# A change to a kernel

A Trainium2 kernel in raw Bass. Each change is traced through the code before it is run; then its result is given, and at the end why.

## The inputs

From the reference program:

~~~python
kernel_name = 'mk_xattn_seq_d4_seqx_r8_4c3444'
~~~

The reference program's inputs, by name, type and shape:

~~~text
x: float32 [8, 128, 256]
ctx_2048: float32 [8, 128, 256]
mask_BxS2_ik0: int32 [8, 128]
mask_BxS2_bf1: bool [8, 128]
mask_Bx1x2048_bf1: bool [8, 1, 256]
L0_xattn_Wqkv0: float32 [3072, 128]
L0_xattn_Wqkv1: float32 [3072, 128]
L0_xattn_Winj0: float32 [3072, 128]
L0_xattn_Winj1: float32 [3072, 128]
L0_xattn_Wo: float32 [128, 1024]
L0_xattn_bo: float32 [128]
L0_xattn_r_w_bias: float32 [16, 64]
L1_xattn_q_w: float32 [256, 256]
L1_xattn_q_b: float32 [256]
L1_xattn_kv_w: float32 [256, 512]
L1_xattn_kv_b: float32 [512]
L1_xattn_out_w: float32 [256, 256]
L1_xattn_out_b: float32 [256]
L1_xattn_postnorm_w: float32 [256]
L1_xattn_mlp_w1: float32 [256, 1024]
L1_xattn_mlp_b1: float32 [1024]
L1_xattn_mlp_w2: float32 [1024, 256]
L1_xattn_mlp_b2: float32 [256]
L2_xattn_ln1_w: float32 [256]
L2_xattn_ln1_b: float32 [256]
L2_xattn_q_w: float32 [256, 256]
L2_xattn_q_b: float32 [256]
L2_xattn_k_w: float32 [256, 256]
L2_xattn_k_b: float32 [256]
L2_xattn_v_w: float32 [256, 256]
L2_xattn_v_b: float32 [256]
L2_xattn_cproj_w: float32 [256, 256]
L2_xattn_cproj_b: float32 [256]
L2_xattn_ln2_w: float32 [256]
L2_xattn_ln2_b: float32 [256]
L2_xattn_fc_w: float32 [256, 1024]
L2_xattn_fc_b: float32 [1024]
L2_xattn_proj_w: float32 [1024, 256]
L2_xattn_proj_b: float32 [256]
L3_xattn_Wq: float32 [128, 128]
L3_xattn_bq: float32 [128]
L3_xattn_Wk: float32 [128, 128]
L3_xattn_bk: float32 [128]
L3_xattn_Wv: float32 [128, 128]
L3_xattn_bv: float32 [128]
~~~

## The kernel

This version passes the check below. Parts that the changes do not touch are left out, as marked.

~~~python
from contextlib import ExitStack
import concourse.bass as bass
from concourse import mybir
from concourse.alu_op_type import AluOpType as ALU
F32 = mybir.dt.float32
BF16 = mybir.dt.bfloat16
I32 = mybir.dt.int32
U8 = mybir.dt.uint8
ACT = mybir.ActivationFunctionType
AX_X = mybir.AxisListType.X
P = 128
B = 8
D = 256
NH = 16
HG = 4
NG = NH // HG
NEG = -(2.0 ** 100)
GELU_C = 0.7978845608028654
# ... lines 19 to 25 stand in the diff
for _name, _n in (("vb1", D), ("ob1", D), ("b2", D), ("vb2", D),
                  ("cb", D), ("pb", D), ("bv", P)):
    ROWS[_name] = (sum(n for _, n in ROWS.values()), _n)
NROWS = sum(n for _, n in ROWS.values())
# ... lines 30 to 36 stand in the diff
DEN_AT = {0: 2, 1: 5}
MX_UNITS = [(0, g, u) for g in range(NG) for u in [*range(STEPS[0]), "T"]]
# ... lines 39 to 49 left out
PROJ = [f"qp{i}" for i in range(4)] + [f"kp{i}" for i in range(4)] + [f"vp{i}" for i in range(4)]
BODY = ["wo", "kp0", "kp1", "kp2", "q1", "k1", "v1", "v1c", "qp0", "o1", "vp0", "oT", "vp1", "m0", "m1", "k2",
# ... lines 52 to 63 stand in the diff
    with ExitStack() as stack:
        def sb(name, shape, dt=F32):
            return stack.enter_context(nc.sbuf_tensor(name, shape, dt))
        def ps(name):
            return stack.enter_context(nc.psum_tensor(name, [P, 512], F32))
        def sem(name):
            return stack.enter_context(nc.semaphore(name))
        MXP = stack.enter_context(nc.psum_tensor("MX", [P, 2, 512], F32))
        MX = [MXP[:, i, :] for i in range(2)]
        SC = [ps(f"SC{i}") for i in range(2)]
        PV = [ps(f"PV{i}") for i in range(2)]
        GP = [ps(f"GP{i}") for i in range(2)]
# ... lines 76 to 85 left out
        cols = sb("cols", [P, NCOLS])
# ... lines 87 to 102 stand in the diff
        zR = sb("zR", [P, D])
        uC = sb("uC", [P, D])
        hT = sb("hT", [P, 2, D])
# ... lines 106 to 119 stand in the diff
        K1 = sb("K1", [P, 2, D])
        K1b = sb("K1b", [P, 2, D], BF16)
        V1 = sb("V1", [P, 2, NH, 32])
        K2 = sb("K2", [P, 2, P])
        K2b = sb("K2b", [P, 2, P], BF16)
        V2 = sb("V2", [P, NH, 32])
        K3 = sb("K3", [P, D])
        K3b = sb("K3b", [P, D], BF16)
        V3 = V1
# ... lines 129 to 132 left out
        xa = sb("xa", [P, D])
# ... lines 134 to 136 left out
        x3 = x1
        stat = sb("stat", [P, 16])
        gate = sb("gate", [P, 3])
        half = sb("half", [P, 1])
        m1row = sb("m1row", [P, P], I32)
        m1col = sb("m1col", [P, 1], I32)
        m2row = sb("m2row", [P, P], U8)
        m2col = sb("m2col", [P, 1], U8)
        m3row = sb("m3row", [P, D], U8)
# ... lines 146 to 148 left out
        b3row = sb("b3row", [P, D], BF16)
        bcol = sb("bcol", [P, 5])
# ... lines 151 to 155 left out
        scratch = nc.dram_tensor("scratch", [P, NG, D], F32, kind="Internal").ap()
        def col(name, i=0):
            return cols[:, COLS[name][0] + i:COLS[name][0] + i + 1]
# ... lines 159 to 167 left out
        const_p, const_v = sem("const_p"), sem("const_v")
        mx_full = [sem(f"mx_full{i}") for i in range(2)]
        gp_full = [sem(f"gp_full{i}") for i in range(2)]
# ... lines 171 to 177 stand in the diff
             "Q0", "Qb", "K0", "V0", "A0", "x0", "x0T", "var0", "pow0", "latT", "lat", "hT", "qs",
             "Qx", "K1", "K1b", "V1", "K2",
             "K2b", "V2", "K3", "K3b", "v3", "V3", "Ax", "U3"))
        (s_res1, s_res2, s_xa, s_ssq, s_var, s_pow, s_xb, s_oT, s_X, s_sq, s_T, s_th, s_G, s_x1, s_x3) = (
            sem("s_" + n) for n in ("res1", "res2", "xa", "ssq", "var", "pow", "xb", "oT", "X", "sq", "T", "th",
                                    "G", "x1", "x3"))
        (s_msk, s_xm, s_nst, s_ninv, s_xn, s_v, s_std, s_o3) = (
            sem("s_" + n) for n in ("msk", "xm", "nst", "ninv", "xn", "v", "std", "o3"))
# ... lines 186 to 189 left out
        def is_last(b):
            return isinstance(b, int) and b == B - 1
        class Order:
# ... lines 193 to 197 left out
            def bank_taken(self, name):
# ... lines 199 to 206 left out
                tile, per_batch, count = TAKEN[name]
# ... lines 208 to 214 stand in the diff
        def mx_bank_taken(b, n):
            L, g, u = MX_UNITS[n - 2]
            k = b - 1 if n < 2 else b
            if u == "T":
                return nmT_ready, SHIFT_N * k + SHIFTS.index((L, g)) + 1
            if u in ("B0", "B1"):
                return s_A0, 4 * k + g + 1
            return mx_done, SC_N * k + SC_BASE[L] + g * STEPS[L] + u + 1
        def pv_bank_taken(b, m):
            k, m = (b - 1, m + PV_N - 2) if m < 2 else (b, m - 2)
            for i in range(4):
                if m == PV0_AT[i]:
                    return s_U0, 4 * k + i + 1
            for i in range(2):
                if m == DEN_AT[i]:
                    return s_R0, 2 * k + i + 1
            if m < PV_BASE[1]:
                return (s_hT, k + 1) if m == 6 else (s_lat, k + 1)
            if m < PV_BASE[3]:
                return s_Ax, 8 * k + m - PV_BASE[1] + 1
            return s_U3, 2 * k + m - PV_BASE[3] + 1
        def wait(eng, s, value):
            if isinstance(value, int) and value <= 0:
                return
            eng.wait_ge(s, value)
# ... lines 240 to 244 left out
            def wait(self, *waits):
                for s, v in waits:
                    wait(self.eng, s, v)
                wait(self.eng, self.s, self.b * self.per_batch + self.n)
                self.eng.tensor_tensor(self.scratch, half[:], half[:], ALU.add).then_inc(self.s, 1)
                self.n += 1
            def end(self):
                assert self.n == self.per_batch, self.n
        class Chain:
# ... lines 254 to 257 left out
            def step(self, instruction, apart=None):
                instruction.then_inc(self.s, 1)
                self.n += 1
                if apart is not None:
                    apart.wait((self.s, self.b * self.per_batch + self.n))
# ... lines 263 to 265 left out
                assert self.n == self.per_batch, self.n
# ... lines 267 to 280 stand in the diff
                    if g + 1 < NG:
                        pairs.setdefault(2 * g - 1, []).append((g + 1, 0))
                        pairs.setdefault(2 * g, []).append((g + 1, 2))
                return [pairs.get(k, []) for k in [*range(8), -1]]
            if L == 2:
                before[-1], before[0], before[1] = [(0, 0), (1, 0), (0, "T"), (2, 0)], [(3, 0)], [(2, "T")]
                return before
# ... lines 288 to 298 stand in the diff
                return units
            at = sum(count for m, count in EARLY.items() if m < n)
            return units[at:at + EARLY.get(n, 0)]
# ... lines 302 to 307 left out
        def _(sp):
# ... lines 309 to 372 left out
        def _(pe):
            def project(name, o, k):
# ... lines 375 to 380 left out
                if name[0] in "qk":
                    for c in range(2):
                        piece, at = divmod((2 * i + c + (8 if name[0] == "k" else 0)) * P, 512)
                        pe.wait_ge(ld_w0[piece], 16)
                        for s in range(2):
                            dst = GP[bank][:, c * D + s * P:c * D + s * P + P]
# ... lines 387 to 395 left out
                                   start=False, stop=True)
# ... lines 397 to 405 stand in the diff
                    if L == 0:
                        pe.wait_ge(s_K0, 4 * b + g + 1)
                def maxima_pair(g, u):
                    n = MX_UNITS.index((L, g, u))
                    for i in range(2):
                        wait(pe, *mx_bank_taken(b, n + i))
                    for s in range(2):
# ... lines 413 to 441 stand in the diff
                    n = MX_UNITS.index((L, g, "T"))
# ... lines 443 to 456 stand in the diff
                        shift_rows(g)
# ... lines 458 to 464 stand in the diff
                    g, i = divmod(k, 2)
                    n = 2 * k
                    if i == 0:
                        pe.wait_ge(nmT_ready, shifts(b, 0, g))
                    for r in range(2):
                        half = slice(64 * r, 64 * r + 64)
# ... lines 471 to 481 left out
                def pv(k):
                    m, i = divmod(k, 2)
                    bank = PV[PV0_AT[m] % 2]
                    pe.wait_ge(p_ready, SC_N * b + 2 * k + 2)
                    if i == 0:
                        wait(pe, *pv_bank_taken(b, PV0_AT[m]))
                    for kc in range(2):
                        for j in range(2):
                            h = 2 * k + j
                            mm = pe.matmul(bank[64 * j:64 * j + 64, i * D:i * D + D], V0[:, kc, h * 64:h * 64 + 64],
                                           Pr[:, h % 4, kc * D:kc * D + D], start=(kc == 0), stop=(kc == 1),
                                           skip_group_check=True)
                            if kc == 1:
                                mm.then_inc(pv_done, 1)
# ... lines 496 to 552 left out
                for m in (2, 3):
# ... lines 554 to 560 stand in the diff
                    heads, kc, w = unit_heads(L, g, u)
                    wait(pe, p_ready, SC_N * b + n - 1)
                    if u == 0:
                        pe.wait_ge(nmT_ready, shifts(b, L, g))
# ... lines 565 to 585 stand in the diff
                for g, u in order_of_maxima(L)[-1]:
# ... lines 587 to 590 left out
                for n, (g, u) in enumerate(units):
# ... lines 592 to 594 left out
                    if n == LAG[L]:
# ... lines 596 to 603 stand in the diff
                return maxima_pass(b, 0, lambda h: K0b[:, h // HG % 2, h // 2 % 2, :], None, [])
            def body(b):
                o = order_of(b)
                def fill(*names):
                    if not is_last(b):
                        for name in names:
                            project(name, o, b + 1)
# ... lines 611 to 708 left out
                fill("vp3")
# ... lines 710 to 724 stand in the diff
            pe.wait_ge(const_p, 3)
# ... lines 726 to 730 left out
        def _(act):
            def take(o, name):
                bank, n = o.at(name)
                act.wait_ge(gp_full[bank], n + 1)
                return GP[bank]
            def project(name, o):
                g = take(o, name)
                i = int(name[-1])
                if name[0] == "k":
                    act.activation(K0[:, 2 * i:2 * i + 2, :].rearrange("p c l -> p (c l)"), g[:], ACT.Copy)\
                        .then_inc(s_K0, 1)
                else:
                    s, w = divmod(i, 2)
# ... lines 744 to 775 stand in the diff
                act.wait_ge(s_xm, b + 1)
                for i, (src, func) in enumerate(((xm, ACT.Copy), (xm, ACT.Square), (m3, ACT.Copy))):
                    act.activation(junk3, src[:], func, accum_out=stat[:, 4 + i:5 + i]).then_inc(s_nst, 1)
                    act.wait_ge(s_nst, 3 * b + i + 1)
            def attention0(b):
# ... lines 781 to 784 left out
                for k in range(8):
# ... lines 786 to 790 left out
                    for n in (2 * k, 2 * k + 1):
# ... lines 792 to 795 left out
                        act.activation(Pr[:, n % 4, :], SC[n % 2][:], ACT.Exp, scale=0.125).then_inc(p_ready, 1)
                    if k == 0 and not is_first(b):
                        moments3(b - 1)
                    if k == 1:
                        cast(b, 0, 3)
# ... lines 801 to 807 stand in the diff
                    n += SC_BASE[L]
                    act.wait_ge(sc_full, SC_N * b + n + 1)
# ... lines 810 to 829 stand in the diff
                    filling()
                for n in range(NG * steps):
                    for g, u in order_of_maxima(L)[n]:
                        if u == "T":
                            shift_rows(b, L, g)
                    exp(n)
# ... lines 836 to 843 stand in the diff
                act.activation(C3[:, 3, :], C3[:, 1, :], ACT.Sqrt).then_inc(s_std, 1)
# ... lines 845 to 855 left out
            def body(b):
                o = order_of(b)
                def fill(*names):
                    if not is_last(b):
                        for name in names:
                            project(name, o)
# ... lines 862 to 908 left out
                def sums(i):
                    act.wait_ge(pv_done, SC_N * b + SC_BASE[3] + 8 * i + 8)
# ... lines 911 to 925 stand in the diff
            act.wait_ge(const_v, 2)
# ... lines 927 to 934 left out
        def _(dve):
            chain = Chain(dve, v_step, V_STEPS)
            apart = Apart(dve, gate[:, 1:2], v_apart, 11)
            def take(o, name):
                bank, n = o.at(name)
                dve.wait_ge(gp_full[bank], n + 1)
                return GP[bank]
            def project(name, o):
                g = take(o, name)
                i = int(name[-1])
                dve.tensor_tensor(Q0[:, 2 * i:2 * i + 2, :], g[:].rearrange("p (c l) -> p c l", c=2),
                                  colrange("rwb", 2 * i, 2 * i + 2).unsqueeze(2).to_broadcast([P, 2, D]), ALU.add)\
# ... lines 947 to 969 stand in the diff
                    dst = nm[:, g % 2, 0, a * u:a * u + a]
                dve.tensor_reduce(dst, MX[n % 2][:].rearrange("p (a k) -> p a k", a=a), AX_X, ALU.max,
                                  negate=True).then_inc(mx_done, 1)
# ... lines 973 to 986 left out
            def attention(b, L, after_step=None, amid=lambda: None):
                for g, u in order_of_maxima(L)[-1]:
                    if (g, u) == (0, "T"):
                        amid()
                    maxima(b, L, g, u)
                if after_step:
                    after_step(-1)
                for n in range(NG * STEPS[L]):
                    for unit in order_of_maxima(L)[n]:
                        maxima(b, L, *unit)
                    if after_step:
                        after_step(n)
# ... lines 999 to 1010 left out
            def quotient(b, L, g):
# ... lines 1012 to 1018 left out
                dve.tensor_tensor(Ax[:, g, :], bank, den, ALU.mult).then_inc(s_Ax, 1)
            def queries(b, o, L, bias):
                g = take(o, f"q{L}")
                n = bias[2] - bias[1]
# ... lines 1023 to 1029 stand in the diff
                    dve.tensor_tensor(
                        Q12[:, HG * i:HG * i + HG, :],
# ... lines 1032 to 1041 stand in the diff
                    h = slice(512 * i, 512 * i + 512)
                    dve.tensor_tensor(X[:, h].rearrange("p (f k) -> p f k", k=P),
# ... lines 1044 to 1070 left out
            def body(b):
# ... lines 1072 to 1074 left out
                def fill(*names):
                    if not is_last(b):
                        for name in names:
                            project(name, o)
# ... lines 1079 to 1136 left out
                dve.tensor_tensor(V3[:, :, :, 0:8], g[:, 0:D].rearrange("p (c h d) -> p c h d", c=2, d=8),
                                  row("bv").rearrange("p (h d) -> p h d", d=8).unsqueeze(1)
                                  .to_broadcast([P, 2, NH, 8]), ALU.add).then_inc(s_v3, 1)
                mlp(b, o, ("n0", "n1"), "fcb", 1)
                g = take(o, "w4")
# ... lines 1142 to 1168 stand in the diff
            dve.wait_ge(const_v, 1)
# ... lines 1170 to 1181 left out
        def _(pool):
# ... lines 1183 to 1218 left out
            def body(b):
# ... lines 1220 to 1229 left out
                    end3(b - 1)
# ... lines 1231 to 1237 stand in the diff
                pool.tensor_tensor(stat0[:, 18:20], stat0[:, 16:18], half[:].to_broadcast([P, 2]), ALU.pow)\
                    .then_inc(s_pow0, 1)
                pool.wait_ge(s_lat, b + 1)
                pool.tensor_tensor(res1[:], lat, row("ob1"), ALU.add).then_inc(s_res1, 1)
# ... lines 1242 to 1253 left out
                pool.tensor_tensor(res2[:], xa[:], row("pb"), ALU.add).then_inc(s_res2, 1)
                pool.wait_ge(s_x3, b + 1)
                pool.wait_ge(s_msk, N_MSK * (b + 1))
                pool.tensor_tensor(xm[:], x3[:], m3[:], ALU.mult).then_inc(s_xm, 1)
# ... lines 1258 to 1264 stand in the diff
            pool.wait_ge(const_p, 1)
# ... lines 1266 to 1273 left out
def launch_constants(np):
# ... lines 1275 to 1285 stand in the diff
    import concourse.bacc as bacc
    from concourse.bass_utils import run_bass_kernel_spmd
    a = {k: np.asarray(v) for k, v in inputs.items()}
    l1 = {k[9:]: v for k, v in a.items() if k.startswith("L1_")}
    l2 = {k[9:]: v for k, v in a.items() if k.startswith("L2_")}
# ... lines 1291 to 1294 left out
    def slots(w):
# ... lines 1296 to 1307 stand in the diff
            "pb": l2["proj_b"], "bv": a["L3_xattn_bv"]}
    ident, hmask, sel = launch_constants(np)
    arrays = {
# ... lines 1311 to 1317 left out
        "w1v": chunks(kv_w[:, :, 1]), "w1o": slots(l1["out_w"]),
# ... lines 1319 to 1325 stand in the diff
    }
# ... lines 1327 to 1334 left out
~~~

## The check

Each version is built for the chip and then run in the instruction-level simulator with its race detector on. The run must end, and the outputs must be finite and agree with the reference within bounds. A version can fail by a data race, a semaphore race, a deadlock, NaN or inf, wrong values, a read of memory that it has not written, or a refusal by the build. The simulator fills memory that was never written with NaN and refuses most reads of bytes that still belong to an earlier tile.

## Change 1, to the kernel above

~~~diff
--- before.py
+++ after.py
@@ -19,7 +19,7 @@
 GELU_A = 0.044715
 COLS = {}
 for _name, _n in (("bo", 1), ("rwb", 8), ("qb1", 2), ("kb1", 2), ("b1", 8), ("qb2", 2), ("kb2", 2),
-                  ("fcb", 8), ("bq", 1), ("bk", 1), ("pw", 2), ("ln1w", 2), ("ln1b", 2), ("ln2w", 2), ("ln2b", 2)):
+                  ("fcb", 8), ("bqm", 4), ("bq", 1), ("bk", 1), ("pw", 2), ("ln1w", 2), ("ln1b", 2), ("ln2w", 2), ("ln2b", 2)):
     COLS[_name] = (sum(n for _, n in COLS.values()), _n)
 NCOLS = sum(n for _, n in COLS.values())
 ROWS = {}
@@ -30,7 +30,7 @@
 STEPS = {0: 4, 1: 2, 2: 1, 3: 4}
 SC_BASE = {0: 0, 1: 16, 2: 24, 3: 28}
 SC_N = 44
-LAG = {1: 1, 2: 1, 3: 1}
+LAG = {1: 1, 2: 1}
 PV_BASE = {0: 0, 1: 8, 2: 12, 3: 16}
 PV_N = 18
 PV0_AT = {0: 0, 1: 1, 2: 3, 3: 4}
@@ -52,12 +52,12 @@
         "qp1", "w2", "kp3", "v2", "yT", "vp2", "q2", "qp2", "o2", "k3", "yT2", "v3", "n0", "n1", "vp3", "w4",
         "q3", "qp3"]
 LAST = [u for u in BODY if u not in PROJ]
-TAKEN = {"wo": ("x0", 1, 1), "q1": ("qs", 3, 1), "k1": ("K1", 1, 1), "v1": ("V1", 2, 1), "v1c": ("V1", 2, 2),
+TAKEN = {"wo": ("x0", 1, 1), "q1": ("qs", 2, 1), "k1": ("K1", 1, 1), "v1": ("V1", 2, 1), "v1c": ("V1", 2, 2),
          "o1": ("xa", 2, 1), "oT": ("oT", 3, 1),
          "m0": ("X", 4, 1), "m1": ("X", 4, 2), "k2": ("K2", 1, 1), "w2": ("x1", 1, 1), "yT": ("oT", 3, 2),
-         "q2": ("qs", 3, 2), "v2": ("V2", 1, 1), "o2": ("xa", 2, 2), "k3": ("K3", 1, 1),
+         "q2": ("qs", 2, 2), "v2": ("V2", 1, 1), "o2": ("xa", 2, 2), "k3": ("K3", 1, 1),
          "yT2": ("oT", 3, 3), "n0": ("X", 4, 3), "n1": ("X", 4, 4), "v3": ("v3", 1, 1), "w4": ("x3", 1, 1),
-         "q3": ("qs", 3, 3)}
+         "q3": ("Q3", 3, 3)}
 TAKEN.update({u: ({"q": "Q0", "k": "K0", "v": "V0"}[u[0]], 4, int(u[-1]) + 1) for u in PROJ})
 def build(nc, z_in, ctxT_in, ctx_in, mask1, mask2, mask3, w0, wo, w1qk, w1v, w1o, w1a, w1b,
           w2qkv, w2o, w2a, w2b, w3, cols_in, rows_in, ident_in, hmask_in, sel_in, out):
@@ -87,16 +87,17 @@
         rows = sb("rows", [P, NROWS])
         ident = sb("ident", [P, P])
         identb = sb("identb", [P, P], BF16)
-        hmask = sb("hmask", [P, 8 + 16 + 128])
-        spread = hmask[:, 24:152].rearrange("p (i c) -> p i c", i=2)
-        sel = sb("sel", [P, 2 * HG, P], BF16)
+        hmask = sb("hmask", [P, 8 + 4 + 128])
+        spread = hmask[:, 12:140].rearrange("p (i c) -> p i c", i=2)
+        sel = sb("sel", [P, 2 * HG + 2, P], BF16)
+        sel3 = sel[:, 2 * HG:2 * HG + 2, :]
         sums2 = sb("sums2", [P, 2, 32])
         stat0 = sb("stat0", [P, 20])
         work = sb("work", [P, 3 * HG * D])
-        sel32 = work[:, 0:2 * HG * P].rearrange("p (h k) -> p h k", k=P)
+        sel32 = work[:, 0:(2 * HG + 2) * P].rearrange("p (h k) -> p h k", k=P)
         A0 = work[:, 0:8 * D].rearrange("p (c l) -> p c l", l=D)
         Q12 = work[:, 0:NH * P].rearrange("p (h l) -> p h l", l=P)
-        Q3 = work[:].rearrange("p (h l) -> p h l", l=D)
+        Q3 = work[:, 8 * D:12 * D].rearrange("p (t l) -> p t l", l=D)
         X, T, G = (work[:, 1024 * i:1024 * i + 1024] for i in range(3))
         zP = sb("zP", [P, D])
         uP = sb("uP", [P, D])
@@ -106,14 +107,17 @@
         Q0 = sb("Q0", [P, 8, D])
         K0 = sb("K0", [P, 8, D])
         K0b = sb("K0b", [P, 2, 2, D], BF16)
-        Qb = sb("Qb", [P, 2, HG, D], BF16)
+        Qb = sb("Qb", [P, 2, 2 * D], BF16)
+        Q3b = sb("Q3b", [P, 4, D], BF16)
         V0 = sb("V0", [P, 2, 1024])
         Pr = sb("Pr", [P, 4, 512])
         Psum = sb("Psum", [P, 4, 512])
         nm = sb("nm", [P, 2, 2, HG], BF16)
-        nmT = sb("nmT", [P, 2, D], BF16)
+        nmT = sb("nmT", [P, 2, P], BF16)
         nm0 = sb("nm0", [P, 2, 2, P], BF16)
         nmT0 = sb("nmT0", [P, 2, D], BF16)
+        nm3 = sb("nm3", [P, 2, 2, P], BF16)
+        nmT3 = sb("nmT3", [P, 2, D], BF16)
         U3 = sb("U3", [P, NG, D])
         x0, lat, junk, rec = (U3[:, i, :] for i in range(4))
         qs = sb("qs", [P, D])
@@ -171,7 +175,7 @@
         sc_full, pv_done, den_done = sem("sc_full"), sem("pv_done"), sem("den_done")
         mx_done, nmT_ready, p_ready, ps_ready = (
             sem(n) for n in ("mx_done", "nmT_ready", "p_ready", "ps_ready"))
-        s_U0, s_R0, s_c3 = sem("s_U0"), sem("s_R0"), sem("s_c3")
+        s_U0, s_R0, s_c3, s_Q3, s_Q3b = (sem("s_" + n) for n in ("U0", "R0", "c3", "Q3", "Q3b"))
         (s_Q0, s_Qb, s_K0, s_V0, s_A0, s_x0, s_x0T, s_var0, s_pow0, s_latT, s_lat, s_hT, s_qs,
          s_Qx, s_K1, s_K1b, s_V1, s_K2,
          s_K2b, s_V2, s_K3, s_K3b, s_v3, s_V3, s_Ax, s_U3) = (sem("s_" + n) for n in (
@@ -208,7 +212,7 @@
                 return by_tile[tile], per_batch * k + count
         by_tile = {"x0": s_x0,  "qs": s_qs, "K1": s_K1, "V1": s_V1,
                    "xa": s_xa, "oT": s_oT, "X": s_X, "K2": s_K2, "x1": s_x1, "V2": s_V2, "K3": s_K3,
-                   "v3": s_v3, "x3": s_x3, "Q0": s_Q0, "K0": s_K0, "V0": s_V0}
+                   "v3": s_v3, "x3": s_x3, "Q3": s_Q3, "Q0": s_Q0, "K0": s_K0, "V0": s_V0}
         def order_of(b):
             return Order(LAST if is_last(b) else BODY, b * (len(BODY) // 2) + len(PROJ) // 2, b)
         prologue = Order(PROJ, 0, None)
@@ -267,14 +271,11 @@
         def shifts(b, L, g):
             return SHIFT_N * b + SHIFTS.index((L, g // 2 * 2 if L == 2 else g)) + 1
         def unit_heads(L, g, u):
-            if L in (0, 3):
-                h = HG * g + 2 * (u // 2)
-                return [h, h + 1], u % 2, D
             return list(range(HG * g, HG * g + HG)), u if L == 1 else 0, P
         def order_of_maxima(L):
             steps = STEPS[L]
             before = [[] for _ in range(NG * steps + 1)]
-            if L == 0:
+            if L in (0, 3):
                 pairs = {-1: [(0, 0), (0, 2), (0, "T"), (1, 0)], 0: [(1, 2)]}
                 for g in range(1, NG):
                     pairs.setdefault(2 * g - 1, []).append((g, "T"))
@@ -288,11 +289,8 @@
             for _, g, u in (unit for unit in MX_UNITS if unit[0] == L):
                 at = g * steps - 1 if u == "T" else g * steps + u - steps - 1
                 before[max(at, -1)].append((g, u))
-            if L == 3:
-                before[-1].remove((1, 0))
-                before[0:4] = [[], [(1, 0), (1, 1)], [(1, 2), (1, 3)], [(1, "T"), (2, 0)]]
             return before
-        EARLY = {11: 1, 12: 1, 13: 1, 14: 1}
+        EARLY = {6: 1, 7: 1, 8: 2}
         def early_maxima(n):
             units = order_of_maxima(0)[-1]
             if n is None:
@@ -397,9 +395,13 @@
                 mm.then_inc(gp_full[bank], 1)
             def maxima_pass(b, L, Kb, mrow, ready):
                 steps = STEPS[L]
-                halves = 2 if L in (0, 3) else 1
                 def ready_group(g):
-                    pe.wait_ge(s_Qb, 17 * b + 4 * L + g + 1 + (L == 3 and g > 0))
+                    if L < 3:
+                        pe.wait_ge(s_Qb, 12 * b + 4 * L + g + 1)
+                    elif g == 0:
+                        pe.wait_ge(s_Q3b, b + 1)
+                    elif g == 2:
+                        pe.wait_ge(s_Q3, 3 * b + 2)
                     if g == 0:
                         for s, v in ready:
                             pe.wait_ge(s, v)
@@ -413,29 +415,42 @@
                         for i in range(2):
                             half = slice(64 * i, 64 * i + 64)
                             mm = pe.matmul(MX[(n + i) % 2][:, s * D:s * D + D],
-                                           Qb[half, g % 2, u // 2, s * P:s * P + P], K0b[half, g % 2, u // 2, :],
+                                           Qb[half, g % 2, u // 2 * D + s * P:u // 2 * D + s * P + P],
+                                           K0b[half, g % 2, u // 2, :],
                                            start=True, stop=True, skip_group_check=True)
+                            if s == 1:
+                                mm.then_inc(mx_full[(n + i) % 2], 1)
+                def maxima_pair3(g, u):
+                    n = MX_UNITS.index((L, g, u))
+                    t = 2 * (g // 2) + u // 2
+                    for i in range(2):
+                        wait(pe, *mx_bank_taken(b, n + i))
+                    for i in range(2):
+                        r = 64 * (g % 2) + 32 * i
+                        pe.matmul(MX[(n + i) % 2][:].rearrange("p (a k) -> p a k", k=D), sel3[r:r + 32, 0, :],
+                                  mrow[r:r + 32, :].unsqueeze(1).to_broadcast([32, 2, D]), start=True, stop=False,
+                                  skip_group_check=True)
+                    for s in range(2):
+                        for i in range(2):
+                            r = 64 * (g % 2) + 32 * i
+                            mm = pe.matmul(MX[(n + i) % 2][:, s * D:s * D + D], Q3b[r:r + 32, t, s * P:s * P + P],
+                                           K3b[r:r + 32, :], start=False, stop=True, skip_group_check=True)
                             if s == 1:
                                 mm.then_inc(mx_full[(n + i) % 2], 1)
                 def maxima(g, u):
                     n = MX_UNITS.index((L, g, u))
                     dst = MX[n % 2]
-                    if (L, g, u) == (3, 0, 2):
-                        pe.wait_ge(s_Qb, 17 * b + 14)
                     wait(pe, *mx_bank_taken(b, n))
                     if mrow is not None:
                         keys = mrow.shape[1]
                         pe.matmul(dst[:].rearrange("p (a k) -> p a k", k=keys), sel[:, 0, :],
                                   mrow.unsqueeze(1).to_broadcast([P, 512 // keys, keys]), start=True, stop=False,
                                   skip_group_check=True)
-                    if L in (0, 3):
-                        parts = [(HG * g + u, s) for s in range(2)]
-                    else:
-                        per = HG // steps
-                        parts = [(HG * g + per * u + j, 0) for j in range(per)]
-                    w = 512 // len(parts)
-                    for j, (h, s) in enumerate(parts):
-                        mm = pe.matmul(dst[:, j * w:j * w + w], Qb[:, g % 2, h % HG, s * P:s * P + P], Kb(h),
+                    per = HG // steps
+                    w = 512 // per
+                    for j in range(per):
+                        h = HG * g + per * u + j
+                        mm = pe.matmul(dst[:, j * w:j * w + w], Qb[:, g % 2, h % HG * P:h % HG * P + P], Kb(h),
                                        start=mrow is None, stop=True, skip_group_check=True)
                     mm.then_inc(mx_full[n % 2], 1)
                 def shift_rows(g):
@@ -443,14 +458,14 @@
                     rows_out = MX[n % 2][:].bitcast(BF16)
                     wait(pe, *mx_bank_taken(b, n))
                     pe.wait_ge(mx_done, SC_N * b + SC_BASE[L] + (g + (2 if L == 2 else 1)) * steps)
-                    if L == 0:
+                    if L in (0, 3):
                         for s in range(2):
-                            mm = pe.transpose(rows_out[:, s * P:s * P + P], nm0[:, g % 2, s, :], identb[:])
+                            mm = pe.transpose(rows_out[:, s * P:s * P + P], (nm3 if L else nm0)[:, g % 2, s, :],
+                                              identb[:])
                     elif L == 2:
                         mm = pe.transpose(rows_out[0:8, 0:P], nm[:, g // 2].rearrange("p s k -> p (s k)"), identb[:])
                     else:
-                        for s in range(halves):
-                            mm = pe.transpose(rows_out[0:4, s * P:s * P + P], nm[:, g % 2, s, :], identb[:])
+                        mm = pe.transpose(rows_out[0:4, 0:P], nm[:, g % 2, 0, :], identb[:])
                     mm.then_inc(mx_full[n % 2], 1)
                 def make(g, u):
                     if u == "T":
@@ -458,7 +473,7 @@
                     else:
                         if u == 0:
                             ready_group(g)
-                        (maxima_pair if L == 0 else maxima)(g, u)
+                        {0: maxima_pair, 3: maxima_pair3}.get(L, maxima)(g, u)
                 return make
             def attention0(b, o, make, between):
                 def scores(k):
@@ -554,7 +569,56 @@
                     spread_out(m)
                 for c in range(4, 8):
                     out_chunk(c)
-            def attention(b, o, L, make, K, Qf, V, v_ready, beside=None, amid=None):
+            def attention3(b, make, amid, beside):
+                def scores(g, kc):
+                    n = SC_BASE[3] + 4 * g + 2 * kc
+                    if kc == 0:
+                        pe.wait_ge(nmT_ready, shifts(b, 3, g))
+                        if g % 2 == 0:
+                            pe.wait_ge(s_Q3, 3 * b + (3 if g else 1))
+                        if g == 0:
+                            pe.wait_ge(s_K3, b + 1)
+                    for e in range(2):
+                        for j in range(2):
+                            r = 64 * (g % 2) + 32 * j
+                            if e == 0:
+                                wait(pe, p_ready, SC_N * b + n - 1 + j)
+                            pe.matmul(SC[j][:, e * D:e * D + D], sel3[r:r + 32, e, :], nmT3[r:r + 32, g % 2, :],
+                                      start=(e == 0), stop=False, skip_group_check=True)
+                    for j in range(2):
+                        r = 64 * (g % 2) + 32 * j
+                        pe.matmul(SC[j][:].rearrange("p (t l) -> p t l", l=D), K3[r:r + 32, kc * P:kc * P + P],
+                                  Q3[r:r + 32, g // 2 * 2:g // 2 * 2 + 2, :], start=False, stop=True,
+                                  skip_group_check=True).then_inc(sc_full, 1)
+                def pv(g, kc):
+                    n = SC_BASE[3] + 4 * g + 2 * kc
+                    m = PV_BASE[3] + g // 2
+                    pe.wait_ge(p_ready, SC_N * b + n + 2)
+                    if g % 2 == 0 and kc == 0:
+                        wait(pe, *pv_bank_taken(b, m))
+                    for s in range(HG):
+                        j, e = divmod(s, 2)
+                        mm = pe.matmul(PV[m % 2][32 * s:32 * s + 32, g % 2 * D:g % 2 * D + D],
+                                       V3[:, kc, HG * g + s, :], Pr[:, (n + j) % 4, e * D:e * D + D],
+                                       start=(kc == 0), stop=(kc == 1), skip_group_check=True)
+                        if e:
+                            mm.then_inc(pv_done, 1)
+                for g, u in order_of_maxima(3)[-1]:
+                    if (g, u) == (0, "T"):
+                        amid()
+                    make(g, u)
+                for k in range(8):
+                    for unit in order_of_maxima(3)[k]:
+                        make(*unit)
+                    scores(*divmod(k, 2))
+                    if k == 1:
+                        pe.wait_ge(s_V3, b + 1)
+                    if k >= 1:
+                        pv(*divmod(k - 1, 2))
+                    beside(k)
+                pv(3, 1)
+                beside(8)
+            def attention(b, o, L, make, K, Qf, V, v_ready, amid=None):
                 steps = STEPS[L]
                 def scores(g, u):
                     n = SC_BASE[L] + g * steps + u
@@ -565,21 +629,20 @@
                     for j, h in enumerate(heads):
                         dst = SC[n % 2][:, j * w:j * w + w]
                         which, shift = (sel[:, h % 8, :], g // 2) if L == 2 else (sel[:, h % HG, :], g % 2)
-                        pe.matmul(dst, which, nmT[:, shift, 0:w], start=(j == 0), stop=False, skip_group_check=True)
+                        pe.matmul(dst, which, nmT[:, shift, :], start=(j == 0), stop=False, skip_group_check=True)
                     pe.matmul(SC[n % 2][:].rearrange("p (h l) -> p h l", l=w), K(heads[0])[:, kc * P:kc * P + P],
                               Qf(heads[0], len(heads)), start=False, stop=True, skip_group_check=True)\
                         .then_inc(sc_full, 1)
                 def pv(g, u):
                     n = SC_BASE[L] + g * steps + u
                     heads, kc, w = unit_heads(L, g, u)
-                    m = PV_BASE[L] + (g // 2 if L == 3 else g)
+                    m = PV_BASE[L] + g
                     pe.wait_ge(p_ready, SC_N * b + n + 1)
-                    if u == 0 and (L < 3 or g % 2 == 0):
+                    if u == 0:
                         wait(pe, *pv_bank_taken(b, m))
-                    at = w * (g % 2) if L == 3 else 0
                     for j, h in enumerate(heads):
                         s = 32 * (h % HG)
-                        dst, v = PV[m % 2][s:s + 32, at:at + w], V(h, kc)
+                        dst, v = PV[m % 2][s:s + 32, 0:w], V(h, kc)
                         mm = pe.matmul(dst, v, Pr[:, n % 4, j * w:j * w + w], start=(kc == 0),
                                        stop=(kc == 1 or L == 2), skip_group_check=True)
                     mm.then_inc(pv_done, 1)
@@ -596,8 +659,6 @@
                         pe.wait_ge(*v_ready)
                     if n >= LAG[L]:
                         pv(*units[n - LAG[L]])
-                    if beside:
-                        beside(n)
                 for unit in units[-LAG[L]:]:
                     pv(*unit)
             def maxima0(b):
@@ -710,15 +771,13 @@
                 mlp_out("w4", 1)
                 g, full = begin("q3", (s_x3, b + 1))
                 pe.matmul(g[:, 0:D], W3[:, 0, :], x3[:], start=True, stop=True).then_inc(full, 1)
-                make = maxima_pass(b, 3, lambda h: K3b[:], b3row[:], [(s_K3b, b + 1)])
+                make = maxima_pass(b, 3, None, b3row[:], [(s_K3b, b + 1)])
                 make0 = None if is_last(b) else maxima0(b + 1)
                 def beside(n):
                     if make0:
                         for unit in early_maxima(n):
                             make0(*unit)
-                attention(b, o, 3, make, lambda h: K3[:], lambda h, n: Q3[:, h % 12:h % 12 + n, :],
-                          lambda h, kc: V3[:, kc, h, :],
-                          (s_V3, b + 1), beside=beside, amid=lambda: fill("qp3"))
+                attention3(b, make, lambda: fill("qp3"), beside)
             for name in PROJ:
                 project(name, prologue, 0)
             pe.wait_ge(const_v, 2)
@@ -744,32 +803,28 @@
                     act.activation(V0[:, s, w * 512:w * 512 + 512], g[:], ACT.Copy).then_inc(s_V0, 1)
             def shift_rows(b, L, g):
                 n = MX_UNITS.index((L, g, "T"))
-                w = D if L in (0, 3) else P
                 act.wait_ge(mx_full[n % 2], b * (MX_N // 2) + n // 2 + 1)
-                if L == 0:
-                    act.activation(nmT0[:, g % 2, :], MX[n % 2][:].bitcast(BF16)[:, 0:D], ACT.Copy)\
+                if L in (0, 3):
+                    act.activation((nmT3 if L else nmT0)[:, g % 2, :], MX[n % 2][:].bitcast(BF16)[:, 0:D], ACT.Copy)\
                         .then_inc(nmT_ready, 1)
                     return
                 rows, ring = (8, g // 2) if L == 2 else (4, g % 2)
-                act.activation(nmT[0:rows, ring, 0:w], MX[n % 2][:].bitcast(BF16)[0:rows, 0:w], ACT.Copy)\
+                act.activation(nmT[0:rows, ring, :], MX[n % 2][:].bitcast(BF16)[0:rows, 0:P], ACT.Copy)\
                     .then_inc(nmT_ready, 1)
             def cast(b, L, g):
                 j = 4 * L + g - 2
-                k, j = (b - 1, j + 16) if j < 0 else (b, j)
+                k, j = (b - 1, j + 12) if j < 0 else (b, j)
                 wait(act, mx_done, SC_N * k + SC_BASE[j // 4] + (j % 4 + 1) * STEPS[j // 4])
-                dst = Qb[:, g % 2]
+                dst = Qb[:, g % 2, :]
                 if L == 0:
                     act.wait_ge(s_K0, 4 * b + g + 1)
                     act.activation(K0b[:, g % 2], K0[:, 2 * g:2 * g + 2, :], ACT.Copy)
                     act.wait_ge(s_Q0, 4 * b + g + 1)
-                    dst, src = Qb[:, g % 2, 0:2, :], Q0[:, 2 * g:2 * g + 2, :]
-                elif L == 3:
-                    act.wait_ge(s_Qx, 11 * b + 8 + g)
-                    src = Q3[:, HG * (g % 3):HG * (g % 3) + HG, :]
+                    src = Q0[:, 2 * g:2 * g + 2, :]
                 else:
-                    act.wait_ge(s_Qx, 11 * b + 4 * (L - 1) + g + 1)
-                    dst, src = Qb[:, g % 2, :, 0:P], Q12[:, HG * g:HG * g + HG, :]
-                act.activation(dst, src, ACT.Copy).then_inc(s_Qb, 1)
+                    act.wait_ge(s_Qx, 8 * b + 4 * (L - 1) + g + 1)
+                    src = Q12[:, HG * g:HG * g + HG, :]
+                act.activation(dst, src.rearrange("p h l -> p (h l)"), ACT.Copy).then_inc(s_Qb, 1)
             def early(b):
                 return [lambda: cast(b, 0, 0), lambda: cast(b, 0, 1), lambda: shift_rows(b, 0, 0)]
             def moments3(b):
@@ -801,7 +856,21 @@
                     if k in (2, 4, 6):
                         evacuate(k // 2 - 1)
                 evacuate(3)
-            def attention(b, L, scale, after=None, amid=None, filling=None):
+            def attention3(b, after):
+                for _, g, u in [(3, *unit) for unit in order_of_maxima(3)[-1]]:
+                    if u == "T":
+                        shift_rows(b, 3, g)
+                for k in range(8):
+                    for g, u in order_of_maxima(3)[k]:
+                        if u == "T":
+                            shift_rows(b, 3, g)
+                    for n in (SC_BASE[3] + 2 * k, SC_BASE[3] + 2 * k + 1):
+                        act.wait_ge(sc_full, SC_N * b + n + 1)
+                        act.wait_ge(pv_done, SC_N * b + n - 3)
+                        act.activation(Pr[:, n % 4, :], SC[n % 2][:], ACT.Exp, bias=bcol[:, 3 + k % 2:4 + k % 2],
+                                       scale=8.0 ** -0.5).then_inc(p_ready, 1)
+                    after(k)
+            def attention(b, L, scale, amid=None, filling=None):
                 steps = STEPS[L]
                 def exp(n):
                     kc = unit_heads(L, *divmod(n, steps))[1]
@@ -810,20 +879,17 @@
                     wait(act, pv_done, SC_N * b + n - 3)
                     if n in (16, 17):
                         act.wait_ge(ps_ready, 7 * b + 7)
-                    bias = {1: bcol[:, kc:kc + 1], 2: bcol[:, 2:3], 3: bcol[:, 3 + kc:4 + kc]}[L]
+                    bias = {1: bcol[:, kc:kc + 1], 2: bcol[:, 2:3]}[L]
                     act.activation(Pr[:, n % 4, :], SC[n % 2][:], ACT.Exp, bias=bias, scale=scale)\
                         .then_inc(p_ready, 1)
-                if L in (1, 2):
-                    cast(b, L, 0)
-                    if amid:
-                        amid()
-                    cast(b, L, 1)
+                cast(b, L, 0)
+                if amid:
+                    amid()
+                cast(b, L, 1)
                 if L == 2:
                     cast(b, L, 2)
                     cast(b, L, 3)
                 shift_rows(b, L, 0)
-                if L == 3:
-                    cast(b, L, 1)
                 if L == 1:
                     cast(b, L, 2)
                 if filling:
@@ -836,8 +902,6 @@
                     g, u = divmod(n + steps + 3, steps)
                     if L != 2 and u == 0 and 2 <= g < NG:
                         cast(b, L, g)
-                    if after:
-                        after(n)
             def std3(b):
                 act.wait_ge(s_v, b + 1)
                 wait(act, st_out, 16 * b)
@@ -911,15 +975,22 @@
                     wait(act, st_u3, 32 * b)
                     act.activation(U3[:, 2 * i:2 * i + 2, :].rearrange("p g i -> p (g i)"), PV[(PV_BASE[3] + i) % 2][:],
                                    ACT.Copy).then_inc(s_U3, 1)
-                act.wait_ge(s_qs, 3 * b + 3)
-                for h in range(HG):
-                    act.activation(Q3[:, h, :], qs[:], ACT.Copy, scale=hmask[:, 8 + h:9 + h])
-                def after(n):
-                    if n == 10:
+                g = take(o, "q3")
+                act.wait_ge(s_Q3b, b + 1)
+                for t, dst in enumerate((Q3, Q3, Q3b, Q3b, Q3, Q3)):
+                    t = (0, 1, 2, 3, 2, 3)[t]
+                    ins = act.activation(dst[:, t, :], g[:, 0:D], ACT.Identity, scale=hmask[:, 8 + t:9 + t],
+                                         bias=col("bqm", t))
+                    if t % 2:
+                        ins.then_inc(s_Q3, 1)
+                def after(k):
+                    if k == 4:
                         sums(0)
-                    if n in (8, 12, 14) and not is_last(b):
-                        early(b + 1)[(8, 12, 14).index(n)]()
-                attention(b, 3, 8.0 ** -0.5, after)
+                    if k in (2, 5) and not is_last(b):
+                        early(b + 1)[(2, 5).index(k)]()
+                attention3(b, after)
+                if not is_last(b):
+                    early(b + 1)[2]()
                 sums(1)
             for name in PROJ[4:]:
                 project(name, prologue)
@@ -947,23 +1018,20 @@
                     .then_inc(s_Q0, 1)
             def maxima(b, L, g, u):
                 steps = STEPS[L]
-                halves = 2 if L in (0, 3) else 1
                 if u == "T":
                     return
-                if L == 0:
+                if L in (0, 3):
                     for v in (u, u + 1):
-                        n = MX_UNITS.index((0, g, v))
+                        n = MX_UNITS.index((L, g, v))
                         dve.wait_ge(mx_full[n % 2], b * (MX_N // 2) + n // 2 + 1)
-                        c = 64 * (v % 2) + v // 2
-                        dve.tensor_reduce(nm0[:, g % 2, :, c:c + 1],
+                        c = 64 * (g % 2) + 32 * (v % 2) + v // 2 if L else 64 * (v % 2) + v // 2
+                        dve.tensor_reduce((nm3 if L else nm0)[:, g % 2, :, c:c + 1],
                                           MX[n % 2][:].rearrange("p (a k) -> p a k", a=2), AX_X, ALU.max,
                                           negate=True).then_inc(mx_done, 1)
                     return
                 n = MX_UNITS.index((L, g, u))
                 dve.wait_ge(mx_full[n % 2], b * (MX_N // 2) + n // 2 + 1)
-                if halves == 2:
-                    dst, a = nm[:, g % 2, :, u], 2
-                elif L == 2:
+                if L == 2:
                     dst, a = nm[:, g // 2, g % 2, :], HG
                 else:
                     a = HG // steps
@@ -1023,7 +1091,7 @@
                 dst, src = (t[:, 0:D].rearrange("p (c k) -> p c k", c=n) for t in (qs, g))
                 dve.tensor_tensor(dst, src, colrange(*bias).unsqueeze(2).to_broadcast([P, n, D // n]), ALU.add)\
                     .then_inc(s_qs, 1)
-                dve.wait_ge(s_qs, 3 * b + L)
+                dve.wait_ge(s_qs, 2 * b + L)
             def blocks12(b, o, L):
                 queries(b, o, L, (f"qb{L}", 0, 2))
                 for i in range(NG):
@@ -1032,10 +1100,6 @@
                         qs[:, i // 2 * P:i // 2 * P + P].unsqueeze(1).to_broadcast([P, HG, P]),
                         hmask[:, HG * (i % 2):HG * (i % 2) + HG].unsqueeze(2).to_broadcast([P, HG, P]), ALU.mult)\
                         .then_inc(s_Qx, 1)
-            def block3(b, dst, h):
-                n = dst.shape[1]
-                return dve.tensor_tensor(dst, qs[:].unsqueeze(1).to_broadcast([P, n, D]),
-                                         hmask[:, 8 + h:8 + h + n].unsqueeze(2).to_broadcast([P, n, D]), ALU.mult)
             def mlp(b, o, names, bias, which):
                 for i, name in enumerate(names):
                     g = take(o, name)
@@ -1142,27 +1206,26 @@
                 dve.wait_ge(s_res2, 2 * b + 2)
                 dve.scalar_tensor_tensor(out=x3[:], in0=g[:, 0:D], scalar=0.5, in1=res2[:], op0=ALU.mult,
                                          op1=ALU.add).then_inc(s_x3, 1)
-                queries(b, o, 3, ("bq", 0, 1))
-                dve.wait_ge(mx_done, SC_N * b + SC_BASE[2] + 3 * STEPS[2])
-                for h in (0, 2):
-                    block3(b, Qb[:, 0, h:h + 2], h).then_inc(s_Qb, 1)
-                def steps3(n):
-                    if n == -1:
-                        block3(b, Q3[:, HG:2 * HG, :], HG).then_inc(s_Qx, 1)
-                    if n == 0:
-                        block3(b, Q3[:, 2 * HG:3 * HG, :], 2 * HG).then_inc(s_Qx, 1)
-                    if n == 1:
+                g = take(o, "q3")
+                for t in range(2):
+                    ins = dve.tensor_scalar(Q3b[:, t, :], g[:, 0:D], col("bq"), hmask[:, 8 + t:9 + t],
+                                            ALU.add, ALU.mult)
+                ins.then_inc(s_Q3b, 1)
+                for unit in order_of_maxima(3)[-1]:
+                    maxima(b, 3, *unit)
+                for k in range(9):
+                    if k < 8:
+                        for unit in order_of_maxima(3)[k]:
+                            maxima(b, 3, *unit)
+                    if k == 0:
                         fill("qp3")
-                    if n == 3:
-                        dve.wait_ge(sc_full, SC_N * b + SC_BASE[3] + 4)
-                        block3(b, Q3[:, 0:HG, :], 3 * HG).then_inc(s_Qx, 1)
                     if not is_last(b):
-                        for unit in early_maxima(n):
+                        for unit in early_maxima(k):
                             maxima(b + 1, 0, *unit)
-                attention(b, 3, steps3)
                 chain.end()
                 apart.end()
             dve.memset(nm0[:], 0.0)
+            dve.memset(nm3[:], 0.0)
             dve.memset(nmT[:], 0.0)
             dve.memset(V1[:], 1.0)
             dve.memset(V2[:], 1.0).then_inc(const_v, 1)
@@ -1231,7 +1294,7 @@
                 apart.wait((ld_msk, 112 * b + 112))
                 for dst, src, value in (
                         (b1row[0:1, 0:P], m1row[0:1, :], NEG), (b2row[0:1, :], m2row[0:1, :], NEG),
-                        (b3row[0:1, :], m3row[0:1, :], NEG), (bcol[:, 0:1], m1col[:], NEG / 16),
+                        (b3row[:], m3row[:], NEG), (bcol[:, 0:1], m1col[:], NEG / 16),
                         (bcol[:, 2:3], m2col[:], NEG / 4), (bcol[:, 3:5], m3col[:], NEG * 8.0 ** -0.5)):
                     pool.tensor_scalar(dst, src, 0.0, value, ALU.is_equal, ALU.mult).then_inc(s_msk, 1)
                 pool.wait_ge(s_var0, b + 1)
@@ -1258,7 +1321,6 @@
                 apart.end()
             pool.memset(b1row[:], 0.0)
             pool.memset(b2row[:], 0.0)
-            pool.memset(b3row[:], 0.0)
             pool.memset(bcol[:], 0.0)
             pool.memset(half[:], -0.5)
             pool.memset(sums2[:], 0.0).then_inc(const_p, 1)
@@ -1275,11 +1337,13 @@
     ident = np.eye(P, dtype=np.float32)
     p = np.arange(P)
     spread = [np.repeat(p[:, None] % 32 == i, 64, axis=1) for i in range(2)]
-    hmask = np.concatenate([p[:, None] // 16 == np.arange(8)[None], p[:, None] // 8 == np.arange(16)[None], *spread],
+    hmask = np.concatenate([p[:, None] // 16 == np.arange(8)[None], p[:, None] // 8 % 4 == np.arange(4)[None], *spread],
                            axis=1)
-    sel = np.zeros((P, 2 * HG, P), np.float32)
+    sel = np.zeros((P, 2 * HG + 2, P), np.float32)
     for h in range(2 * HG):
         sel[h, h] = sel[64 + h, h] = 1.0
+    for e in range(2):
+        sel[e::32, 2 * HG + e] = 1.0
     return ident, hmask.astype(np.float32), sel
 def kernel(**inputs):
     import numpy as np
@@ -1296,12 +1360,20 @@
         out = np.zeros((NG, HG, 32, w.shape[1]), w.dtype)
         out[:, :, :16] = w.reshape(NG, HG, 16, -1)
         return out.reshape(NG, P, -1).transpose(1, 0, 2)
+    def rows3(w):
+        return w.reshape(2, 2, 2, 2, 8, -1).transpose(1, 2, 0, 3, 4, 5).reshape(w.shape)
+    bq = rows3(a["L3_xattn_bq"])
+    bqm = np.zeros((4, P), bq.dtype)
+    for t in range(4):
+        for r in range(4):
+            at = slice(32 * r + 8 * t, 32 * r + 8 * t + 8)
+            bqm[t, at] = bq[at]
     w0 = np.stack([a["L0_xattn_" + n].T for n in ("Wqkv0", "Winj0", "Wqkv1", "Winj1")], axis=1)
     w0 = w0.reshape(P, 4, 6, 512).transpose(2, 0, 1, 3)
     kv_w, kv_b = l1["kv_w"].reshape(D, D, 2), l1["kv_b"].reshape(D, 2)
     parts = {"bo": a["L0_xattn_bo"], "rwb": a["L0_xattn_r_w_bias"].reshape(-1), "qb1": l1["q_b"],
              "kb1": kv_b[:, 0], "b1": l1["mlp_b1"], "qb2": l2["q_b"], "kb2": l2["k_b"], "fcb": l2["fc_b"],
-             "bq": a["L3_xattn_bq"], "bk": a["L3_xattn_bk"], "pw": l1["postnorm_w"], "ln1w": l2["ln1_w"],
+             "bqm": bqm.reshape(-1), "bq": bq, "bk": rows3(a["L3_xattn_bk"]), "pw": l1["postnorm_w"], "ln1w": l2["ln1_w"],
              "ln1b": l2["ln1_b"], "ln2w": l2["ln2_w"], "ln2b": l2["ln2_b"]}
     rows = {"vb1": kv_b[:, 1], "ob1": l1["out_b"], "b2": l1["mlp_b2"],
             "vb2": l2["v_b"], "cb": l2["cproj_b"],
@@ -1319,7 +1391,7 @@
         "w1a": chunks(l1["mlp_w1"]), "w1b": chunks(l1["mlp_w2"]),
         "w2qkv": np.stack([chunks(l2[n]) for n in ("q_w", "k_w", "v_w")], axis=1),
         "w2o": slots(l2["cproj_w"]), "w2a": chunks(l2["fc_w"]), "w2b": chunks(l2["proj_w"]),
-        "w3": np.stack([a["L3_xattn_" + n].T for n in ("Wq", "Wk", "Wv")], axis=1),
+        "w3": np.stack([rows3(a["L3_xattn_Wq"]).T, rows3(a["L3_xattn_Wk"]).T, a["L3_xattn_Wv"].T], axis=1),
         "cols_in": np.concatenate([columns(parts[n]) for n in COLS], axis=1),
         "rows_in": np.concatenate([rows[n] for n in ROWS]).reshape(1, NROWS),
         "ident_in": ident, "hmask_in": hmask, "sel_in": sel,
~~~

### Trace

1. Hunks in order.
- `COLS` gains `bqm` (4 columns). `LAG` loses L3.
- `TAKEN`: `qs` counts 2 per batch; `q3` is released by `Q3` (3 per batch).
- `hmask` shrinks to 140 columns; `sel` grows to 10 slots with `sel3`.
- `Q3` becomes `[P,4,256]` at `work[2048:3072]`; `Qb` is `[P,2,512]`; `Q3b`, `nm3`, `nmT3` are new; `nmT` narrows.
- Semaphores `s_Q3`, `s_Q3b` are new; `by_tile` gains Q3.
- `order_of_maxima(3)` follows L0's; `EARLY` moves to 6, 7, 8.
- PE gains `maxima_pair3` and `attention3` with 32-row operands.
- ACT builds Q3 and half of Q3b, and gets its own `attention3`; DVE builds the rest of Q3b and drops `block3`.
- Pool writes all of `b3row`. The host permutes Wq, Wk, bq, bk with `rows3`.

2. Head layout. `rows3` reshapes heads as bits (a,b,c,d), h = 8a+4b+2c+d, and stores them in order (b,c,a,d). Partition is 64b+32c+8(2a+d). PE uses g = 2a+b, so r = `64 * (g % 2) + 32 * i` gives c = i, and `t = 2 * (g // 2) + u // 2` gives d = u//2. For h=6 (g=1, s=2: c=1, d=0) the rows are 96..103, r=96, t=0. `hmask[8+t]` is `p // 8 % 4 == t`, which keeps exactly those rows of the block. `pv` takes V by `HG * g + s` with s=2j+e, and Wv and bv stay unpermuted. Heads agree.

3. Are bias and mask equal on the two builders? DVE computes (g+bq)*mask; ACT computes mask*g+`bqm`, where `bqm[t, at] = bq[at]` covers the same rows. Same value, and `bk` is permuted along with Wk.

4. Shifts. DVE writes column 64(g%2)+32(v%2)+v//2 of `nm3`; transposed, row r+d holds the head's negated max. `sel3[r:r+32, e, :]` has its one in row e of each block, from `sel[e::32, 2 * HG + e] = 1.0`. With e=d the correct row is added to `SC[j][:, e*D:...]`. Other rows of nmT3 must be finite: `dve.memset(nm3[:], 0.0)`, and ACT copies all 128 partitions before PE reads.

5. Accumulation bits. In scores, e=0 starts on bank SC[j] and clears the whole bank; e=1 with start=False overwrites the clear half, then K3·Q3 adds over 512 columns. In `maxima_pair3` the mask matmul covers all 512 columns with start=True, and Q3b·K3b adds. In PV, the even group's kc=1 is issued before the odd group's kc=0 start in the same bank, so no open sum is cleared.

6. Row tiles: the Trainium skill states that matmuls from different row tiles must not write one bank at once. Within a pair, i=0 uses rows r and one bank, i=1 rows r+32 and the other. MX's same bank gets row 0 for g=0 and row 96 for g=1 (n shifts by 5), but `mx_bank_taken` waits for the consumer of unit n-2 in between. SC[j] changes from row 32j to 64+32j only after `p_ready >= n-1+j`. The `wait` sits at e==0, before each j's first write. Operands starting at 96 are tile position (96,0), which the skill lists.

7. Who fills `b3row` rows 32, 64, 96? `(b3row[:], m3row[:], NEG)` reads m3row on all partitions. The load of m3row is left out; `m3`, multiplied with the whole x3, needs the mask on every partition, but how m3 is made is not printed. Nothing printed shows the rows empty.

8. q3 bank: DVE reads it twice and increments `s_Q3b`; ACT does `act.wait_ge(s_Q3b, b + 1)` before six reads. DVE and ACT thus never read that PSUM bank together. The next user waits s_Q3 = 3k+3, which ACT reaches on its last read and DVE's reads precede. qp3 goes to the other bank, released by s_x3.

9. Do Q3 waits match writes? ACT order is Q3[0], Q3[1] (3b+1), Q3b[2], Q3b[3] (3b+2), Q3[2], Q3[3] (3b+3). PE waits 3b+1 at scores g=0, 3b+2 at maxima g=2, 3b+3 at scores g=2. Maxima g=0 and g=1 use t=0,1, covered by `s_Q3b`. Identity with pointer scale and bias is an ordinary ACT form. Two F32 pointer scalars in DVE's `tensor_scalar` share a dtype.

10. Q3 overlies G now. ACT writes after gp_full of q3, behind s_x3, behind w4 and the MLP. The MLP body is left out; the previous Q3 covered the same bytes, and the new first writes come behind the x3 dependency as well.

11. Schedule of L3. Order: [-1] (0,0),(0,2),T0,(1,0); k=0 (1,2); k=1 T1,(2,0); k=2 (2,2); k=3 T2,(3,0); k=4 (3,2); k=5 T3. At k=3 PE's (3,0) uses n=61,62 and needs T2's copy; ACT does `shift_rows` before exps 6,7, after exps of k=2, whose scores are already issued. No cycle. nmT3[0] is overwritten at ACT k=3, after sc_full of g=0's four units; nmT3[1] at k=5, after g=1's k=3.

12. Pr ring. Each `pv` increments pv_done at s=1 and s=3, one per unit, 16 in all. ACT's `pv_done >= n-3` matches slot n-4. `sums(0)` at k=4 needs base+8, which pv(1,1) supplies at PE's k=4, after exps through unit 7.

13. Early work. L3 maxima end at k=5 on DVE, so mx_done stays ordered. ACT casts for b+1 at k=2 and k=5; `j + 12` yields j=10 and 11, waiting L2 units 3 and 4, the last users of the two Qb slots. PE makes (0,0) at 6, (0,2) at 7, T and (1,0) at 8. (1,0) needs nmT_ready from ACT's `early(b + 1)[2]()` after its loop; that needs only T, issued earlier. DVE's k=8 then follows.

14. Counters: s_Qb is 12 per batch with 12 casts, s_Qx 8 with two blocks12, s_qs 2. Hidden lines using old multiples cannot be judged. Qb as 512 flat columns suits `u // 2 * D` and `h % HG * P`. Net SBUF growth is about 2 KiB; the total cannot be formed.

15. Weighing: no fault followed to an end. The riskiest access is the 32-row operands writing shared MX and SC banks, closed by `wait(pe, *mx_bank_taken(b, n + i))` and the per-j `p_ready` wait. Residual doubt lies in row-96 operands at build and unprinted lines. The forecast is a pass.

Verdict before the run: it passes the check (chance of passing: 82 in 100).

### Result

The version passed the check. It also gave the right result on a Trainium2 chip.

## Why change 1 passed

A near version failed with a data race:

~~~text
PsumBankConflict: PSUM bank conflict (core 0): Activation READ(GP0) and the earlier DVE READ(GP0) both use PSUM bank 6, partitions 0-31, and nothing orders them: the earlier instruction is DVE instruction #133 and engine Activation is only synchronized with DVE instructions through #131.
[cut]
~~~

From that version to this one:

~~~diff
--- before.py
+++ after.py
@@ -977,4 +977,5 @@
                                    ACT.Copy).then_inc(s_U3, 1)
                 g = take(o, "q3")
+                act.wait_ge(s_Q3b, b + 1)
                 for t, dst in enumerate((Q3, Q3, Q3b, Q3b, Q3, Q3)):
                     t = (0, 1, 2, 3, 2, 3)[t]
~~~

The q3 product is read straight from its PSUM bank by two engines. DVE forms `Q3b[:, t, :]` for t = 0 and 1 with two `tensor_scalar` reads of `g[:, 0:D]`. ACT reads the same columns six times to build `Q3` and the other two `Q3b` slots. Both take the bank on the same `gp_full` count, so that wait does not order them against each other. The line that orders them is ACT's `act.wait_ge(s_Q3b, b + 1)`; DVE increments `s_Q3b` on its second read.

The near version lacks only that line. Its message names `Activation READ(GP0)` against the earlier `DVE READ(GP0)`, bank 6, with ACT synchronized through #131 while the read is #133. That read is likely one of the two `tensor_scalar` instructions; the message does not print the opcodes.

The deciding rule is in the message and in the Trainium skill's PSUM page: two engines may not use one bank and quadrant unordered, and two reads count.

The same wait also makes the bank's release counter cover both readers. `"q3": ("Q3", 3, 3)` frees it on ACT's last increment, which covers DVE's reads only because ACT waited for them. The near version was not run on a chip, going by what is printed. The passing version was, with the right result.

The trace in hindsight. Step 8 decided it: it quotes the added wait, keeps DVE and ACT off the bank together and covers the release.

False, step 13: "L3 maxima end at k=5 on DVE". The last reduces are unit (3,2) at k=4; at k=5 DVE meets only T, which returns at once. The ordering it supports stands.

Step 14's "Net SBUF growth is about 2 KiB" holds: it is 16 − 48 + 512 − 2048 + 2048 − 512 + 1024 + 1024 = 2016 bytes per partition.

Steps 7, 10 and 14 rested partly on left-out lines: the `m3row` load, the MLP body and old counter multiples. The pass settles these for this input, and the build's acceptance settles the row-96 operands. Step 15 names row tiles as riskiest; the near run points to step 8's bank.

To carry over. When a change makes a second engine read a PSUM result directly, check for a wait that orders the two engines' reads of that bank, and that the bank's release counter covers both readers.
